# Flamingo-style cosine cross-attention block with routed and shared expert feed-forward

A Trainium2 kernel in raw Bass, and a series of changes to it. Each change is traced through the code, then its result is given.

The kernel takes 4096 tokens in eight chunks of 512 columns: the tensor engine forms values, norms and dot products in PSUM banks, and the scalar, vector and GpSimd engines turn them into an attention term that is added to `X`. The normalised rows go to DRAM as `xrow` and as fp16 high and low halves in `xtd`, from which `XTC` is loaded for the shared expert. The shared weights in `SHST` are scaled and cut into two fp16 halves in `WS`, and the routed weights are cut likewise into `WR`. Each engine runs its own program, and named semaphores with explicit counts order every exchange between engines and with the DMA queues.

## The inputs

The reference program's inputs, by name, type and shape:

~~~text
x: float32 [16, 256, 256]
ctx_768: float32 [16, 256, 192]
g_xattn: float32 [1]
g_ffn: float32 [1]
L0_xattn_Wv: float32 [128, 256]
L0_xattn_bv: float32 [128]
L0_xattn_Wt: float32 [128, 192]
L0_xattn_bt: float32 [128]
L0_ffn_router_w: float32 [256, 16]
L0_ffn_expert_bias: float32 [16]
L0_ffn_shared_w1: float32 [1, 256, 1024]
L0_ffn_shared_w2: float32 [1, 256, 1024]
L0_ffn_shared_w3: float32 [1, 1024, 256]
L0_ffn_routed_w1: float32 [16, 256, 256]
L0_ffn_routed_w2: float32 [16, 256, 256]
L0_ffn_routed_w3: float32 [16, 256, 256]
~~~

## The kernel

This version passes the check below. Parts that the changes do not touch are left out, as marked.

~~~python
import concourse.bass as bass
from concourse import mybir
from contextlib import ExitStack
P = 128
def flamingo_block(nc, x, x_t, ctx_t, g_xattn, g_ffn, wv_t, bv, wt_t, bt, router_w, expert_bias,
                   shared_w1, shared_w2, shared_w3, routed_w1, routed_w2, routed_w3, out):
    F32, F16, I32, U32 = mybir.dt.float32, mybir.dt.float16, mybir.dt.int32, mybir.dt.uint32
    ALU = mybir.AluOpType
    ACT = mybir.ActivationFunctionType
    AX = mybir.AxisListType
    ds = bass.ds
    B, S, D = x.shape
    TOK = B * S
    NT = TOK // P
    CW = 512
    TPC = CW // P
    NC = TOK // CW
    KD = D // P
    TD = ctx_t.shape[0]
    KT = TD // 2
    H = wv_t.shape[1]
    E = router_w.shape[1]
    SH = shared_w1.shape[2]
    J = SH // P
    RH = routed_w1.shape[2]
    PARTS = 2
    PR = P // PARTS
    NRUN = -(-((2 * TOK + E * (PR - 1)) // PR) // PARTS)
    NRUN += NRUN % 2
    NBLK = -(-NRUN // 8) * 8
    NW = NBLK // 4
    WE = 2 * KD * RH + (RH // P) * D
    WH = WE // 2
    W3E = 2 * KD * RH
    WSH = 2 * KD * SH + J * D
    W3S = 2 * KD * SH
    WSCALE = 64.0
    LN_EPS = 1e-5
    INV_EPS = 1e8
    TINY = 1e-30
    x_tiles = x.rearrange("b s d -> (b s) d").rearrange("(t p) d -> p t d", p=P)
    out_tiles = out.rearrange("b s d -> (b s) d").rearrange("(t p) d -> p t d", p=P)
    xrow = nc.dram_tensor("xrow", (TOK, D), F32, kind="Internal").ap()
    xtd = nc.dram_tensor("xtd", (NC * P, 2 * KD * CW), F16, kind="Internal").ap()
    yrow = nc.dram_tensor("yrow", (NRUN * P, D), F32, kind="Internal").ap()
    xrow_tiles = xrow.rearrange("(t p) d -> p t d", p=P)
    ctx = ExitStack()
    with ctx:
        def sb(name, shape, dt):
            return ctx.enter_context(nc.sbuf_tensor(name, shape, dt))
        def sem(name):
            return ctx.enter_context(nc.semaphore(name))
        X = sb("X", [P, NT, D], F32)
        WR = sb("WR", [P, E * 2 * WE], F16)
        WS = sb("WS", [P, 2, WSH], F16)
        XTC = sb("XTC", [P, 2, 2, KD, CW], F16)
        GS = sb("GS", [P, 2, 2, CW], F16)
        SIL = sb("SIL", [P, 2, CW], F32)
        G = sb("G", [P, 2, CW], F32)
        STAGE = sb("STAGE", [P, 2, WE], F32)
        ROWS = sb("ROWS", [P, 8, D], F32)
        XG = ROWS[:, 0:4, :]
        YS = ROWS[:, 4:8, :]
        YG = ROWS[:, :, :].rearrange("p (t k) d -> p t k d", k=2)
        rows_row = ROWS[:, :, :].rearrange("p a b -> p (a b)")
        RAMP_P, RAMP_B = rows_row[:, 0:P], rows_row[:, P:P + NBLK]
        NUMBERS = rows_row[:, 256:256 + NT]
        LOWF, HIGHF = (rows_row[:, at:at + 2 * NT].rearrange("p (k t) -> p k t", k=2) for at in (288, 352))
        LOWS = rows_row[:, 512:1024].bitcast(F16).rearrange("p (u k t n) -> p u k t n", u=2, k=2, t=2)
        HIGHS = rows_row[:, 1024:1024 + 4 * NBLK].bitcast(F16).rearrange("p (u k t n) -> p u k t n", u=2, k=2, t=2)
        XTB = sb("XTB", [P, 4, 2, KD, P], F16)
        GT = sb("GT", [P, 2, 2, RH // P, P], F16)
        ident = sb("ident", [P, P], F32)
        before = sb("before", [P, P], F32)
        ones = sb("ones", [P, P], F32)
        wv = sb("wv", [P, KD, H], F32)
        wt_all = sb("wt", [P, 2, H], F32)
        wt = wt_all[0:KT]
        rw = sb("rw", [P, KD, 2 * E], F32)
        LTS = sb("LTS", [P, P], F32)
        btc = sb("btc", [P, 1], F32)
        bias16 = sb("bias16", [P, E], F32)
        gates_in = sb("gates_in", [P, 2], F32)
# ... lines 84 to 118 left out
        SHST = arena([WSH])
        TT = arena([TOK])
        SQT = arena([2, CW])
        XT01 = arena([2 * KD, CW])
        VT = arena([CW])
        SQV = arena([CW])
        M = arena([TPC, D])
        SLOT = 2 * WE
        arena_at[0] = E * SLOT - 2 * 2 * TOK
        CTX_FROM = -(-arena_at[0] // SLOT)
        CTX = arena([2, TOK])
        rows_f = ROWS[:, :, :].rearrange("p a b -> p (a b)").rearrange("p (s k n) -> p s k n", s=2, k=KD)
        XT = [XT01[:, 0:KD, :], XT01[:, KD:2 * KD, :], rows_f[:, 0], rows_f[:, 1], SIL[:, :, :], G[:, :, :]]
        SDROW = GS[:, :, :, :].rearrange("p a b n -> p (a b n)").bitcast(F32)
        BVR = GT[:, :, :, :, :].rearrange("p a b k n -> p (a b k n)").bitcast(F32)[:, 0:H]
# ... lines 134 to 137 left out
        XHL = stage_f[:, TPC * D + KD * CW:TPC * D + 2 * KD * CW].bitcast(F16)\
# ... lines 139 to 143 left out
        SCS = arena([NT, E])
        SEL = arena([NT, E])
        EQ = arena([NT, E])
        RE = arena([NT, E])
        OH0 = arena([NT, E])
        OH1 = arena([NT, E])
        OHS = arena([NT, E])
        INCA = arena([NT // 2 + NT, E])
        INCB = arena([NT // 2 + NT, E])
        PA = arena([NT, E])
        PB = arena([NT, E])
        UNDER = -(-arena_at[0] // SLOT)
        assert UNDER * SLOT <= 2 * WSH
        def raw_slot(k):
            return WR[:, k * SLOT:(k + 1) * SLOT].bitcast(F32)
        CUT_ORDER = [(e - 1, raw_slot(e)) for e in range(CTX_FROM, E)] + [(E - 1, STAGE[:, 0, :])]
        EARLY = len(CUT_ORDER) - 1
        CUT_ORDER += [(e - 1, raw_slot(e)) for e in range(UNDER + 1, CTX_FROM - 1)] + [(CTX_FROM - 2, STAGE[:, 1, :])]
        LATE = len(CUT_ORDER)
        CUT_ORDER += [(e - 1, raw_slot(e)) for e in range(1, UNDER)] + [(UNDER - 1, STAGE[:, 0, :])]
        assert sorted(e for e, _ in CUT_ORDER) == list(range(E))
        OH = [OH0, OH1]
# ... lines 166 to 179 left out
        bank = [ctx.enter_context(nc.psum_tensor(f"bank{i}", [P, CW], F32)) for i in range(8)]
        HIDDEN = ((bank[2], bank[5]), (bank[0], bank[1]))
        ROW_BANKS = ((3, 4), (3, 4), (6, 3), (4, 6), (3, 4), (6, 7), (3, 4), (6, 7))
        def shared_acc(c, i):
            return bank[ROW_BANKS[c][i // 2]][:, (i % 2) * D:(i % 2 + 1) * D]
        XB = (bank[2], bank[5])
        GB = (bank[3], bank[6])
        YB = (bank[4], bank[7])
        GATED = ((GS[:, 0, 0, :], GS[:, 0, 1, :]), (GS[:, 1, 0, :], GS[:, 1, 1, :]),
# ... lines 189 to 194 left out
        ld_x = [sem(f"ld_x{i}") for i in range(4)]
        ld_shared = sem("ld_shared")
        ld_bias = sem("ld_bias")
        pool_apart = sem("pool_apart")
        dve_apart = sem("dve_apart")
        c_mem = sem("c_mem")
        c_ready = sem("c_ready")
        ws_hi = sem("ws_hi")
        ws_lo = sem("ws_lo")
        tanh_done = sem("tanh_done")
        tgs_done = sem("tgs_done")
        t_mm = sem("t_mm")
        t_sq = sem("t_sq")
        t_norm = sem("t_norm")
        t_sqrt = sem("t_sqrt")
        rt_ready = sem("rt_ready")
        ve1_ready = sem("ve1_ready")
        sd1_ready = sem("sd1_ready")
        clip1_ready = sem("clip1_ready")
        bv4_ready = sem("bv4_ready")
        sdrow_zero = sem("sdrow_zero")
        sd_t = sem("sd_t")
        sdrow_ready = sem("sdrow_ready")
        cs_mm = sem("cs_mm")
        wv_ready = sem("wv_ready")
        ld_xt = [sem(f"ld_xt{c}") for c in range(NC)]
# ... lines 221 to 286 left out
        b_glo = sem("b_glo")
        b_y = sem("b_y")
        b_yev = sem("b_yev")
        st_y = [sem(f"st_y{i}") for i in range(4)]
        yg = [sem(f"yg{i}") for i in range(4)]
        cmb = sem("cmb")
        st_out = sem("st_out")
        NSMALL = 3 * 16
        CTX_PARTS = (0, CW, 2 * CW, 4 * CW, 6 * CW, 8 * CW)
        WP = WSH // NC
        LAST = NC - 1
        HW = CW // 2
        NORM_TILES = ((0, NT // 4), (NT // 4, NT))
        FILL = 8
        NCA = NC // 2
        NSA = NCA * J
        def blocks_in_slot(u):
            return (NRUN - u + 3) // 4
        EX = 4
        NSE = NSA + EX
        POOL_FROM, POOL_TO = 2, NSE - 2
        TABLE_FROM = 2 * J - 1
        def based(c):
            return c + 1 if c < NCA else c + 2
        CUTS = [0] * (J + 5) + [2, 1] * 10 + [1] * 2 + [0]
        assert len(CUTS) == NSE and sum(CUTS) == 2 * E
        FIRST, LEFT = NSE + 4, NC * J - 1 - (NSE + 4)
        TILES = {FIRST + q: (q + 1) * NT // LEFT - q * NT // LEFT for q in range(LEFT)}
        assert sum(TILES.values()) == NT
        def odd_half(w, b):
            e = (w >> (4 * (b % 4 + 2))) & (E - 1)
            return WR[:, :].rearrange("p (e h n) -> p e h n", e=E, h=2)[:, ds(e, 1), :, :]\
                .rearrange("p a h n -> p (a h) n")
        block = ctx.enter_context(nc.Block())
        @block.sync
        def _(sp):
# ... lines 323 to 325 left out
            def load_xt(c):
                sp.dma_start(XT[c % 6], xt_k[:, :, c * CW:(c + 1) * CW]).then_inc(ld_xt[c], 16)
            ctx_k = ctx_t.rearrange("(k p) n -> p k n", p=KT)
            def load_ctx(i):
                part = slice(CTX_PARTS[i], CTX_PARTS[i + 1])
                sp.dma_start(CTX[0:KT, :, part], ctx_k[:, :, part]).then_inc(ld_ctx[i], 16)
            def load_x(i):
                sp.dma_start(X[:, i * (NT // 4):(i + 1) * (NT // 4), :],
                             x_tiles[:, i * (NT // 4):(i + 1) * (NT // 4), :]).then_inc(ld_x[i], 16)
# ... lines 335 to 359 left out
                    .then_inc(ld_raw[m], 16)
            def store_chunk(c):
                sp.wait_ge(xl2, c + 1)
                sp.dma_start(xrow_tiles[:, ds(c * TPC, TPC), :], XL2).then_inc(st_rows, 16)
                sp.wait_ge(hl2, c + 1)
                sp.dma_start(xtd[ds(c * P, P), :], XHL.rearrange("p a k n -> p (a k n)")).then_inc(st_xt, 16)
            for c in (6, 7):
                sp.wait_ge(v_mm, c - 5)
                load_xt(c)
            with sp.Fori(0, 3) as c:
                store_chunk(c)
            sp.wait_ge(st_xt, 3 * 16)
            for u in range(2):
                sp.dma_start(XTC[:, u, :, :, :].rearrange("p a k n -> p (a k n)"),
                             xtd[u * P:(u + 1) * P, :]).then_inc(ld_xtc[u], 16)
            with sp.Fori(3, NC) as c:
                store_chunk(c)
            sp.wait_ge(st_rows, NC * 16)
            sp.wait_ge(st_xt, NC * 16)
            sp.wait_ge(t_mm, NC)
            for m in range(EARLY):
                load_raw(m)
            sp.wait_ge(added, 2 * NC)
            sp.wait_ge(r_mm, NC)
            for m in range(EARLY, LATE):
# ... lines 385 to 390 left out
            def store_block(i, u):
                sp.wait_ge(b_yev, i * 4 + (u + 1))
                sp.dma_start(yrow[ds(i * (4 * P) + u * P, P), :], YS[:, u, :]).then_inc(st_y[u], 16)
            with sp.Fori(0, NRUN // 4) as i:
                for u in range(4):
# ... lines 396 to 402 left out
            for c in range(LAST):
                sp.wait_ge(s_base, based(c))
                sp.wait_ge(cmb, c * (2 * TPC) + 2 * TPC)
                sp.dma_start(out_tiles[:, ds(c * TPC, TPC), :], X[:, ds(c * TPC, TPC), :]).then_inc(st_out, 16)
            for h in range(2):
                sp.wait_ge(s_base, based(LAST) + h)
# ... lines 409 to 414 left out
        def _(pool):
            pool.memset(rw[:, :, :], 0.0).then_inc(rw_pad, 1)
            pool.memset(ident[:, :], 0.0).then_inc(c_mem, 1)
            pool.memset(before[:, :], 1.0).then_inc(c_mem, 1)
            pool.memset(ones[:, :], 1.0)
# ... lines 420 to 423 left out
            pool.affine_select(out=before[:, :], in_=before[:, :], compare_op=ALU.is_ge, fill=0.0,
                               base=-1, pattern=[[1, P]], channel_multiplier=-1).then_inc(c_ready, 1)
            pool.iota(row_iota[:, :], pattern=[[1, PARTS]], base=0, channel_multiplier=PARTS,
                      allow_small_or_imprecise_dtypes=True)
# ... lines 428 to 432 left out
            pool.iota(rev[:, :], pattern=[[-1, E]], base=E, channel_multiplier=0,
                      allow_small_or_imprecise_dtypes=True).then_inc(c_ready, 1)
            pool.memset(SDROW, 0.0).then_inc(sdrow_zero, 1)
            pool.wait_ge(ld_small, NSMALL)
            pool.tensor_tensor(BV4, ident[:, 0:TPC].unsqueeze(2).to_broadcast([P, TPC, H]),
                               BVR.unsqueeze(1).to_broadcast([P, TPC, H]), ALU.mult).then_inc(bv4_ready, 1)
            def cut(c):
                pool.wait_ge(x2t, c * 2 + 2)
                pool.sem_inc(pool_apart, 1)
                pool.tensor_tensor(XHL[:, 1], X2T, XHL[:, 0], ALU.subtract).then_inc(hl2, 1)
            def add_attention(c):
                for u in range(2):
                    pool.wait_ge(cos_done, c * 2 + (u + 1))
                    xs = X[:, ds(c * TPC + 2 * u, 2), :]
                    pool.tensor_tensor(xs, xs, M[:, 2 * u:2 * u + 2, :], ALU.add).then_inc(added, 1)
# ... lines 448 to 495 left out
        def _(act):
# ... lines 497 to 502 left out
            act.dma_start(bias16[:, :], expert_bias.partition_broadcast(P)).then_inc(ld_bias, 16)
            act.wait_ge(c_ready, 1)
            act.preload_act_table(ACT.Tanh)
            act.wait_ge(ld_gates, 32)
# ... lines 507 to 516 left out
            def deviation1(i):
                tiles = slice(*NORM_TILES[i])
                act.wait_ge(ve1_ready, i + 1)
                act.activation(tmp1[:, tiles], var1[:, tiles], ACT.Sqrt).then_inc(sd1_ready, 1)
            def deviation_rows(i):
                act.wait_ge(sd_t, i + 1)
                for b, at, n in (((3, 0, 2 * P),), ((3, 2 * P, 2 * P), (4, 4 * P, 4 * P)))[i]:
                    last = act.activation(SDROW[0:TPC, at:at + n], bank[b][0:TPC, at % CW:at % CW + n], ACT.Copy)
                last.then_inc(sdrow_ready, 1)
            def lead_v(c, first=False):
                act.wait_ge(v_mm, c + 1)
                if not first:
                    act.wait_ge(n_mm, c)
                act.activation(SQV, bank[5][:, :], ACT.Square).then_inc(v_sqr, 1)
                if not first:
                    act.wait_ge(dot, c * 2)
                act.activation(VT, bank[5][:, :], ACT.Copy, scale=tg[:, 0:1]).then_inc(v_sq, 1)
            def lead_norm(c, first=False):
                act.wait_ge(n_mm, c + 1)
                if not first:
                    act.wait_ge(rv_ready, c)
                act.activation(vn[:, :], bank[2][:, 0:TPC], ACT.Sqrt).then_inc(vn_sq, 1)
            def scales(c, first=False):
                act.wait_ge(rv_ready, c + 1)
                act.wait_ge(rb, c + 1)
                for u in range(2):
                    if not first:
                        act.wait_ge(added, c * 2 + (u - 1))
                    for i in range(2):
                        last = act.activation(M[:, 2 * u + i, :], bank[6][:, u * D:(u + 1) * D], ACT.Copy,
                                              scale=rv[:, 2 * u + i:2 * u + i + 1])
                    last.then_inc(m_ready, 1)
            def lag(c, first=False):
                for u in range(2):
                    act.wait_ge(t2, c * 2 + (u + 1))
                    if u == 0 and not first:
                        act.wait_ge(lt_mm, c)
                        act.wait_ge(hl2, c)
                        act.wait_ge(st_xt, c * 16)
                    half = bank[3 + u][:, :].rearrange("p (k n) -> p k n", k=KD)
                    act.activation(X2T[:, :, u * D:(u + 1) * D], half, ACT.Copy).then_inc(x2f, 1)
                    act.activation(XHL[:, 0, :, u * D:(u + 1) * D], half, ACT.Copy).then_inc(x2t, 1)
            def logits(c, at, first=False):
                act.wait_ge(lt_mm, c + 1)
                if not first:
                    act.wait_ge(r_mm, c)
                act.activation(LTS[:, :], at, ACT.Copy).then_inc(lt_out, 1)
            def weights_hi(c):
                act.activation(WS[:, 0, ds(c * WP, WP)], SHST[:, ds(c * WP, WP)], ACT.Copy, scale=WSCALE)\
                    .then_inc(ws_hi, 1)
            def deviation(c):
                act.wait_ge(s2_aggr, c + 1)
                act.activation(sd2[:, :], mv2[:, :, 1], ACT.Sqrt, bias=eps[:, :]).then_inc(sd2_ready, 1)
            text(0)
            text(1)
            text(2)
            text(3)
            deviation1(0)
            text(4)
            text(5)
# ... lines 577 to 579 left out
            lead_v(0, True)
            text(7)
            act.wait_ge(t_norm, NC)
            act.activation(tn[:, :], bank[2][:, 0:NT], ACT.Sqrt).then_inc(t_sqrt, 1)
            lead_norm(0, True)
            scales(0, True)
            deviation1(1)
            lead_v(1)
            deviation_rows(1)
            lead_norm(1)
            deviation(0)
            scales(1)
            lag(0, True)
            act.wait_ge(ld_shared, 48)
            weights_hi(0)
            weights_hi(1)
            lead_v(2)
            logits(0, bank[1][:, 0:P], True)
            lead_norm(2)
            deviation(1)
            weights_hi(2)
            with act.Fori(2, LAST) as c:
                scales(c)
                lag(c - 1)
                lead_v(c + 1)
                logits(c - 1, bank[1][:, 0:P])
                lead_norm(c + 1)
                deviation(c)
                weights_hi(c + 1)
            scales(LAST)
            lag(LAST - 1)
            def silu(n, j, first=False):
                a = j % 2
                act.wait_ge(s_h, n + 1)
                if not first:
                    act.wait_ge(s_g, n - 1)
                act.activation(SIL[:, a, :], HIDDEN[a][0][:, :], ACT.Silu, scale=1.0 / WSCALE).then_inc(s_sil, 1)
            def hidden_hi(n, j):
                a = j % 2
                act.wait_ge(s_g, n + 1)
                if n >= 3:
                    act.wait_ge(s_y, n - 2)
                act.activation(GATED[n % 3][0], G[:, a, :], ACT.Copy).then_inc(s_ghi, 1)
            def routed_hi(m, h):
                e, raw = CUT_ORDER[m]
# ... lines 625 to 628 left out
                act.activation(WR[:, e * SLOT + h * WH:e * SLOT + (h + 1) * WH], raw[:, h * WH:(h + 1) * WH],
                               ACT.Copy, scale=WSCALE).then_inc(w_hi, 1)
            act.preload_act_table(ACT.Silu)
            silu(0, 0, True)
# ... lines 633 to 668 left out
            def r_silu(b, u, first=False):
                act.wait_ge(b_h, b + 1)
                if not first:
                    act.wait_ge(b_g, b - 1)
                act.activation(SIL[:, u, 0:RH], bank[u][:, 0:RH], ACT.Silu, scale=1.0 / WSCALE).then_inc(b_sil, 1)
            def g_hi(b, u, first=False):
                act.wait_ge(b_tg, b + 1)
# ... lines 676 to 679 left out
            def odd_second(b, w, first=False):
                if not first:
                    act.wait_ge(b_y, b - 1)
                act.activation(W3[:, b % 2], odd_half(w, b)[:, :, W3E:WE], ACT.Copy).then_inc(odd_w3, 1)
            act.wait_ge(s_g, NSE)
            x_hi(0)
# ... lines 686 to 710 left out
            for h in range(2):
                part = slice(h * HW, (h + 1) * HW)
                act.activation(SIL[:, a, part], HIDDEN[a][0][:, part], ACT.Silu, scale=1.0 / WSCALE).then_inc(s_sil, 1)
            act.wait_ge(s_y, n - 2)
            for h in range(2):
                part = slice(h * HW, (h + 1) * HW)
                act.wait_ge(s_g, n + 1 + h)
                act.activation(GATED[n % 3][0][:, part], G[:, a, part], ACT.Copy).then_inc(s_ghi, 1)
        @block.vector
        def _(dve):
            own1 = [0]
            def link1(ins):
                own1[0] += 1
                ins.then_inc(s1, 1)
                dve.wait_ge(s1, own1[0])
            def statistics(g):
                dve.wait_ge(ld_x[g], 16)
                for t in range(g * (NT // 4), (g + 1) * (NT // 4)):
                    last = dve.bn_stats(st[:, t, :], X[:, t, :])
                link1(last)
            def variances(i):
                tiles = slice(*NORM_TILES[i])
                dve.tensor_tensor(gsum[:, tiles], st[:, tiles, 1], st[:, tiles, 4], ALU.subtract)
                link1(dve.tensor_tensor(var1[:, tiles], st[:, tiles, 2], st[:, tiles, 5], ALU.add))
                dve.tensor_scalar(gsum[:, tiles], gsum[:, tiles], 0.5, None, ALU.mult)
                link1(dve.tensor_scalar(var1[:, tiles], var1[:, tiles], 1.0 / D, LN_EPS, ALU.mult, ALU.add))
                link1(dve.tensor_tensor(rstd1[:, tiles], gsum[:, tiles], gsum[:, tiles], ALU.mult))
                dve.tensor_tensor(var1[:, tiles], var1[:, tiles], rstd1[:, tiles], ALU.add).then_inc(ve1_ready, 1)
            def inverse_deviations(i):
                tiles = slice(*NORM_TILES[i])
                dve.wait_ge(sd1_ready, i + 1)
                link1(dve.reciprocal(rstd1[:, tiles], tmp1[:, tiles]))
                dve.tensor_scalar(clip1[:, tiles], rstd1[:, tiles], INV_EPS, None, ALU.mult).then_inc(clip1_ready, 1)
            def inverse_norm(c, first=False):
                dve.wait_ge(vn_sq, c + 1)
                if not first:
                    dve.wait_ge(m_ready, c * 2)
                dve.tensor_scalar(vn[:, :], vn[:, :], TINY, None, ALU.max).then_inc(rv_own, 1)
                dve.wait_ge(rv_own, c + 1)
                dve.reciprocal(rv[:, :], vn[:, :]).then_inc(rv_ready, 1)
            def attend(c):
                for u in range(2):
                    dve.wait_ge(dot, c * 2 + (u + 1))
                    dve.wait_ge(m_ready, c * 2 + (u + 1))
                    for i in range(2):
                        last = dve.scalar_tensor_tensor(out=M[:, 2 * u + i, :], in0=M[:, 2 * u + i, :],
                                                        scalar=clip1[:, ds(c * TPC + (2 * u + i), 1)],
                                                        in1=bank[u][:, i * D:(i + 1) * D],
                                                        op0=ALU.min, op1=ALU.mult)
                    last.then_inc(cos_done, 1)
            def statistics2(c):
                for u in range(2):
                    dve.wait_ge(added, c * 2 + (u + 1))
                    dve.sem_inc(dve_apart, 1)
                    for i in range(2):
                        last = dve.bn_stats(st2[:, 2 * u + i, :],
                                            X[:, ds(c * TPC + (2 * u + i), 1), :].rearrange("p a n -> p (a n)"))
                last.then_inc(s2, 1)
# ... lines 769 to 782 left out
                    last = dve.tensor_scalar(XL2[:, k, :],
                                             X[:, ds(c * TPC + k, 1), :].rearrange("p a n -> p (a n)"),
                                             mv2[:, k, 0:1], rs2[:, k:k + 1], ALU.subtract, ALU.mult)
                last.then_inc(xl2, 1)
            def weights_lo(c):
                dve.wait_ge(ws_hi, c + 1)
                dve.scalar_tensor_tensor(out=WS[:, 1, ds(c * WP, WP)], in0=SHST[:, ds(c * WP, WP)], scalar=WSCALE,
                                         in1=WS[:, 0, ds(c * WP, WP)], op0=ALU.mult, op1=ALU.subtract)\
                    .then_inc(ws_lo, 1)
            statistics(0)
            variances(0)
            dve.wait_ge(tanh_done, 1)
            dve.tensor_scalar(tgs[:, :], tg[:, 1:2], 1.0 / WSCALE, None, ALU.mult).then_inc(tgs_done, 1)
            dve.wait_ge(cs_mm, 1)
            for k in range(KD):
                last = dve.scalar_tensor_tensor(out=wv[:, k, :], in0=bank[6][:, 0:H], scalar=-1.0 / D, in1=wv[:, k, :],
                                                op0=ALU.mult, op1=ALU.add)
            last.then_inc(wv_ready, 1)
            inverse_deviations(0)
            statistics(1)
            statistics(2)
            statistics(3)
            variances(1)
            dve.wait_ge(t_sqrt, 1)
            link1(dve.tensor_scalar(tn[:, :], tn[:, :], TINY, None, ALU.max))
            dve.reciprocal(rt[:, :], tn[:, :]).then_inc(rt_ready, 1)
            inverse_norm(0, True)
            dve.wait_ge(clip1_ready, 1)
            attend(0)
            statistics2(0)
            deviations2(0)
            inverse_deviations(1)
            inverse_norm(1)
            dve.wait_ge(clip1_ready, 2)
            normalise2(0, True)
            with dve.Fori(1, LAST - 1) as c:
                attend(c)
# ... lines 820 to 833 left out
            def link(ins):
                own[0] += 1
                ins.then_inc(r, 1)
                dve.wait_ge(r, own[0])
            def over_tiles(a):
                return a.unsqueeze(1).to_broadcast([P, NT, E])
            def over_experts(a):
                return a.unsqueeze(2).to_broadcast([P, NT, E])
            PADT = NT // 2
            PADE = E // 2
            def rows_flat(a):
                return a.rearrange("p a b -> p (a b)")
            def prepare():
                dve.memset(INCA[:, 0:PADT, :], 0.0)
                dve.memset(INCB[:, 0:PADT, :], 0.0)
                dve.memset(ea[:, 0:PADE], 0.0)
                dve.memset(eb[:, 0:PADE], 0.0)
            def selection_scores():
                dve.wait_ge(ld_bias, 16)
                dve.wait_ge(c_ready, 2)
                dve.wait_ge(sig, 1)
                link(dve.tensor_tensor(SEL, SCS, over_tiles(bias16[:, :]), ALU.add))
            def choose(k):
                link(dve.tensor_reduce(m1[:, :], SEL, AX.X, ALU.max))
                link(dve.tensor_tensor(EQ, SEL, over_experts(m1[:, :]), ALU.is_equal))
            def choose_lowest(k):
                link(dve.tensor_tensor(RE, EQ, over_tiles(rev[:, :]), ALU.mult))
                link(dve.tensor_reduce(rm[:, :], RE, AX.X, ALU.max))
                link(dve.tensor_tensor(OH[k], over_experts(rm[:, :]), over_tiles(rev[:, :]), ALU.is_equal))
            def exclude_first():
                link(dve.scalar_tensor_tensor(out=SEL, in0=OH[0], scalar=-1e30, in1=SEL,
                                              op0=ALU.mult, op1=ALU.add))
# ... lines 866 to 870 left out
            def take_totals():
                dve.wait_ge(rank, 2)
                link(dve.tensor_copy(rows_flat(INCA[:, PADT:PADT + NT, :]), bank[7][:, :]))
            def sum_tiles(src, dst, step):
                link(dve.tensor_tensor(dst[:, PADT:PADT + NT, :], src[:, PADT:PADT + NT, :],
                                       src[:, PADT - step:PADT - step + NT, :], ALU.add))
# ... lines 877 to 897 left out
            def slots_of_choice(k):
                link(dve.tensor_tensor(EQ, OH[k], PA, ALU.mult))
                link(dve.tensor_reduce(gsum[:, :], EQ, AX.X, ALU.add))
                link(dve.tensor_copy(posi[:, k, :], gsum[:, :]))
# ... lines 902 to 907 left out
            def columns(g):
# ... lines 909 to 919 left out
                dve.tensor_tensor(high, high, NUMBERS[:, tiles].unsqueeze(1).unsqueeze(3).to_broadcast([P, 2, 2, NBLK]),
                                  ALU.mult).then_inc(columns_ready, 1)
            def token_numbers():
                dve.wait_ge(summed, NT // 2)
                dve.tensor_scalar(idx[:, :], bank[7][:, 0:NBLK], float(TOK // 2), None, ALU.add).then_inc(idx_ok, 1)
            def block_experts(ends):
                for s in range(PARTS):
# ... lines 927 to 930 left out
            def block_words():
                dve.wait_ge(word_mm, 1)
                dve.tensor_copy(blk_word[:, :], bank[6][0:1, 0:PARTS * NW]).then_inc(routed_ok, 1)
# ... lines 934 to 944 left out
            def add_routed(t, slot, count, chunks):
# ... lines 946 to 948 left out
                for k in range(2):
                    if k == 1:
                        dve.wait_ge(cmb, t * 2 + 1)
                    dve.scalar_tensor_tensor(out=xs, in0=YG[:, slot, k, :], scalar=gate[:, k, ds(t, 1)],
                                             in1=xs, op0=ALU.mult, op1=ALU.add).then_inc(cmb, 1)
            def gate_hidden(n, j, first=False, pool=None):
                a = j % 2
                dve.wait_ge(s_sil, n + 1)
                if not first:
                    dve.wait_ge(s_ghi, n - 1)
                if pool is not None:
                    dve.wait_ge(s_glo0, pool)
                elif not first:
                    dve.wait_ge(s_glo, n - 1 if n - 2 < POOL_FROM else n - 1 - (POOL_TO - POOL_FROM))
                dve.scalar_tensor_tensor(out=G[:, a, :], in0=HIDDEN[a][1][:, :], scalar=1.0 / WSCALE,
                                         in1=SIL[:, a, :], op0=ALU.mult, op1=ALU.mult).then_inc(s_g, 1)
            def hidden_lo(n, j):
                a = j % 2
                dve.wait_ge(s_ghi, n + 1)
                hi, lo = GATED[n % 3]
                dve.tensor_tensor(lo, G[:, a, :], hi, ALU.subtract).then_inc(s_glo, 1)
            def routed_lo(m, h):
                e, raw = CUT_ORDER[m]
# ... lines 972 to 977 left out
                    .then_inc(w_lo, 1)
            attend(LAST)
            statistics2(LAST)
            gate_hidden(0, 0, True)
            deviations2(LAST)
            normalise2(LAST)
            gate_hidden(1, 1, True)
            hidden_lo(0, 0)
            hidden_lo(1, 1)
            prepare()
            gate_hidden(2, 0)
            gate_hidden(3, 1)
            selection_scores()
            choose(0)
            gate_hidden(4, 0, pool=1)
            choose_lowest(0)
            exclude_first()
            gate_hidden(5, 1, pool=2)
            choose(1)
            gate_hidden(6, 0, pool=3)
            choose_lowest(1)
            dve.tensor_tensor(OHS, OH[0], OH[1], ALU.add).then_inc(ohs_ready, 1)
            gate_hidden(7, 1, pool=4)
            take_totals()
            sum_tiles(INCA, INCB, 1)
# ... lines 1003 to 1035 left out
            def x_lo(b):
                dve.wait_ge(b_xhi, b + 1)
                dve.tensor_tensor(XTB[:, b % 4, 1], XB[b % 2][:, 0:KD * P].rearrange("p (k n) -> p k n", k=KD),
                                  XTB[:, b % 4, 0], ALU.subtract).then_inc(b_xlo, 1)
            def gated(b, u, first=False):
                dve.wait_ge(b_sil, b + 1)
                if not first:
                    dve.wait_ge(b_tg, b - 1)
                dve.scalar_tensor_tensor(out=G[:, u, 0:RH], in0=bank[u][:, RH:2 * RH], scalar=1.0 / WSCALE,
                                         in1=SIL[:, u, 0:RH], op0=ALU.mult, op1=ALU.mult).then_inc(b_g, 1)
            def g_lo(b, u):
                dve.wait_ge(b_ghi, b + 1)
                dve.tensor_tensor(GT[:, u, 1], GB[u][:, 0:RH].rearrange("p (k n) -> p k n", k=RH // P),
                                  GT[:, u, 0], ALU.subtract).then_inc(b_glo, 1)
            def rows(b):
                u = b % 4
# ... lines 1052 to 1055 left out
            def odd_first(b, w, first=False):
                if not first:
                    dve.wait_ge(b_h, b - 1)
                dve.tensor_copy(W12[:, b % 2], odd_half(w, b)[:, :, 0:W3E]).then_inc(odd_w12, 1)
# ... lines 1060 to 1121 left out
        def _(pe):
            pe.wait_ge(c_ready, 1)
            for i in range(FILL):
                pe.matmul(bank[7][:, 0:P], ident[:, :], ones[:, :], start=True, stop=True)
# ... lines 1126 to 1145 left out
            def column_sums():
                for k in range(KD):
                    last = pe.matmul(bank[6][:, 0:H], ones[:, :], wv[:, k, :], start=(k == 0), stop=(k == KD - 1))
                last.then_inc(cs_mm, 1)
            def deviation_rows(i):
                pe.wait_ge(sd1_ready, i + 1)
                for c in ((0, 1), range(2, NC))[i]:
                    last = pe.transpose(bank[3 + c // 4][0:TPC, c % 4 * P:(c % 4 + 1) * P],
                                        tmp1[:, c * TPC:(c + 1) * TPC], ident[:, :])
                last.then_inc(sd_t, 1)
            def values(c, first=False):
                pe.wait_ge(ld_xt[c], 16)
                if first:
                    pe.wait_ge(wv_ready, 1)
                    pe.wait_ge(bv4_ready, 1)
                else:
                    pe.wait_ge(v_sq, c)
                for k in range(KD):
                    pe.matmul(bank[5][:, :], wv[:, k, :], XT[c % 6][:, k, :], start=(k == 0), stop=False,
                              skip_group_check=True)
                pe.wait_ge(sdrow_ready, 1 if c < 2 else 2)
                for i in range(TPC):
                    last = pe.matmul(bank[5][:, i * P:(i + 1) * P], BV4[:, i, :], SDROW[:, c * P:(c + 1) * P],
                                     start=False, stop=(i == TPC - 1), skip_group_check=True)
                last.then_inc(v_mm, 1)
            def row_norms(c, first=False):
                if first:
                    pe.wait_ge(rt_ready, 1)
                else:
                    pe.wait_ge(m_ready, c * 2)
                for i in range(TPC):
                    last = pe.matmul(bank[6][:, i * P:(i + 1) * P], rt[:, ds(c * TPC + i, 1)].to_broadcast([P, P]),
                                     ident[:, :], start=True, stop=True)
                last.then_inc(rb, 1)
            def v_norms(c, first=False):
                pe.wait_ge(v_sqr, c + 1)
                pe.wait_ge(t_sqrt, 1) if first else pe.wait_ge(vn_sq, c)
                for k in range(TPC):
                    last = pe.matmul(bank[2][:, k:k + 1], SQV[:, k * P:(k + 1) * P], ones[:, 0:1],
                                     start=True, stop=True)
                last.then_inc(n_mm, 1)
            def dots(c, first=False, logits=None):
                pe.wait_ge(v_sq, c + 1)
                for u in range(2):
                    if not first:
                        pe.wait_ge(cos_done, c * 2 + (u - 1))
                    if u == 1 and logits is not None:
                        pe.wait_ge(lt_out, logits + 1)
                    for i in range(2):
                        last = pe.matmul(bank[u][:, i * D:(i + 1) * D], VT[:, (2 * u + i) * P:(2 * u + i + 1) * P],
                                         TT[:, ds(c * CW + u * S, S)], start=True, stop=True)
                    last.then_inc(dot, 1)
            def transpose2(c):
                pe.wait_ge(xl2, c + 1)
                for u in range(2):
                    if c == 0:
                        pe.wait_ge(sdrow_ready, 2)
                    else:
                        pe.wait_ge(x2t, c * 2 + (u - 1))
                    for k in range(KD):
                        for i in range(2):
                            last = pe.transpose(bank[3 + u][:, k * D + i * P:k * D + (i + 1) * P],
                                                XL2[:, 2 * u + i, k * P:(k + 1) * P], ident[:, :])
                    last.then_inc(t2, 1)
            def router(c, at):
                pe.wait_ge(x2f, c * 2 + 2)
                for k in range(KD):
                    for i in range(TPC):
                        last = pe.matmul(at[32 * i:32 * i + 32, :], rw[:, k, :], X2T[:, k, i * P:(i + 1) * P],
                                         start=(k == 0), stop=(k == KD - 1), tile_position=(0, 32 * i))
                last.then_inc(lt_mm, 1)
            def router_rows(c):
                pe.wait_ge(lt_out, c + 1)
                pe.matmul(bank[7][:, ds(c * (TPC * E), TPC * E)], LTS[:, :],
                          ident[:, :].rearrange("p (i s) -> p i s", s=32)[:, :, 0:E],
                          start=True, stop=True).then_inc(r_mm, 1)
# ... lines 1222 to 1230 left out
            text(6)
            values(0, True)
            text(7)
            t_norms(LAST)
            dots(0, True)
            v_norms(0, True)
            row_norms(0, True)
            values(1)
            deviation_rows(1)
            row_norms(1)
            v_norms(1)
            dots(1)
            values(2)
            transpose2(0)
            pe.wait_ge(cos_done, 4)
            router(0, bank[1][:, 0:P])
            v_norms(2)
            row_norms(2)
            for c in range(2, LAST):
                router_rows(c - 2)
                dots(c, logits=c - 2)
                transpose2(c - 1)
                values(c + 1)
                pe.wait_ge(cos_done, c * 2 + 2)
                router(c - 1, bank[1][:, 0:P])
                v_norms(c + 1)
                row_norms(c + 1)
            dots(LAST, logits=LAST - 2)
            router_rows(LAST - 2)
            transpose2(LAST - 1)
            def ranks():
                pe.wait_ge(ohs_ready, 1)
                pe.matmul(bank[6][:, :], before[:, :], OHS.rearrange("p a b -> p (a b)"), start=True, stop=True)\
                    .then_inc(rank, 1)
                pe.wait_ge(sig, 1)
                pe.matmul(bank[7][:, :], ones[:, :], OHS.rearrange("p a b -> p (a b)"), start=True, stop=True)\
                    .then_inc(rank, 1)
# ... lines 1268 to 1297 left out
                elif half == 0 and c > NCA + 1:
                    pe.wait_ge(s_base, based(c - 2))
            def shared_rows(n, j, half=None):
                if isinstance(n, int) and POOL_FROM <= n < POOL_TO:
                    pe.wait_ge(s_glo0, n + 1 - POOL_FROM)
                elif isinstance(n, int) and n < POOL_FROM:
                    pe.wait_ge(s_glo, n + 1)
                else:
                    pe.wait_ge(s_glo, n + (1 - (POOL_TO - POOL_FROM) + (half or 0)))
                at = W3S + j * D
                for i in range(TPC) if half is None else (2 * half, 2 * half + 1):
                    if j == 0 and n > 0 and i % 2 == 0:
                        banks_free(n, i // 2)
                    acc = shared_acc(n // J, i)
                    for m, (gx, wx) in enumerate(((0, 0), (0, 1), (1, 0))):
                        last = pe.matmul(acc, GATED[n % 3][gx][:, i * P:(i + 1) * P], WS[:, wx, at:at + D],
                                         start=(n in (NSE, n - j) and m == 0 and i % 2 == 0),
                                         stop=((j == J - 1 or n == NSE - 1) and m == 2),
                                         skip_group_check=True)
# ... lines 1317 to 1327 left out
            def late_rows(n):
                shared_rows(n, n % J)
# ... lines 1330 to 1343 left out
            hidden(0, 0, 0, first=True, load=16)
            pe.wait_ge(m_ready, 2 * NC)
            router(LAST - 1, bank[6][:, 0:P])
            pe.wait_ge(cos_done, 2 * NC)
# ... lines 1348 to 1359 left out
            LAST_WORD = (NRUN - 1) // 4 * 4 - 2
            def experts(i):
                w = pe.value_load(blk_word[0:1, ds(i, 1)])
                return [(w >> (4 * k)) & (E - 1) for k in range(6)]
            def weights(e, at, n):
                return WR[:, :].rearrange("p (e n) -> p e n", e=E)[:, ds(e, 1), at:at + n]\
                    .rearrange("p a n -> p (a n)")
# ... lines 1367 to 1447 left out
_INS = ["x", "x_t", "ctx_t", "g_xattn", "g_ffn", "wv_t", "bv", "wt_t", "bt", "router_w", "expert_bias",
        "shared_w1", "shared_w2", "shared_w3", "routed_w1", "routed_w2", "routed_w3"]
def kernel(x, ctx_768, g_xattn, g_ffn, L0_xattn_Wv, L0_xattn_bv, L0_xattn_Wt, L0_xattn_bt, L0_ffn_router_w,
# ... lines 1451 to 1463 left out
    for name, a in zip(_INS, given):
        a = np.ascontiguousarray(a)
        arrays[f"in_{name}"] = a
        args.append(nc.dram_tensor(f"in_{name}", a.shape, mybir.dt.from_np(a.dtype), kind="ExternalInput").ap())
    args.append(nc.dram_tensor("out", tuple(x.shape), mybir.dt.float32, kind="ExternalOutput").ap())
# ... lines 1469 to 1472 left out
~~~

## The check

Each version is built for the chip and then run in the instruction-level simulator with its race detector on. The run must end, and the outputs must be finite and agree with the reference within bounds. A version can fail by a data race (a PSUM bank conflict among them), a semaphore race, a deadlock, NaN or inf, wrong values, a read of memory that it has not written, or a refusal by the build. The simulator fills memory that was never written with NaN and refuses most reads of bytes that still belong to an earlier tile.

## Change 1, to the kernel above

~~~diff
--- before.py
+++ after.py
@@ -293,7 +293,7 @@
         st_out = sem("st_out")
         NSMALL = 3 * 16
         CTX_PARTS = (0, CW, 2 * CW, 4 * CW, 6 * CW, 8 * CW)
-        WP = WSH // NC
+        WP = W3S // NC
         LAST = NC - 1
         HW = CW // 2
         NORM_TILES = ((0, NT // 4), (NT // 4, NT))
@@ -366,13 +366,13 @@
             for c in (6, 7):
                 sp.wait_ge(v_mm, c - 5)
                 load_xt(c)
-            with sp.Fori(0, 3) as c:
+            with sp.Fori(0, 4) as c:
                 store_chunk(c)
             sp.wait_ge(st_xt, 3 * 16)
             for u in range(2):
                 sp.dma_start(XTC[:, u, :, :, :].rearrange("p a k n -> p (a k n)"),
                              xtd[u * P:(u + 1) * P, :]).then_inc(ld_xtc[u], 16)
-            with sp.Fori(3, NC) as c:
+            with sp.Fori(4, NC) as c:
                 store_chunk(c)
             sp.wait_ge(st_rows, NC * 16)
             sp.wait_ge(st_xt, NC * 16)
~~~

The change sets `WP` from `W3S` instead of `WSH`, and splits the sync engine's `store_chunk` loops at 4 instead of 3. Two things are to be checked: whether the `XTC` loads read `xtd` rows only after the stores of those rows have landed, and whether every column of `WS` that `hidden` and `shared_rows` read has been written by `weights_hi` and `weights_lo`.

In `store_chunk(c)` the store to rows `c * P` of `xtd` adds 16 to `st_xt`; the two loads read rows 0 to 255, chunks 0 and 1. `sp.Fori(0, 4)` issues a fourth store before `sp.wait_ge(st_xt, 3 * 16)`. That store needs `hl2` at 4, hence `cut(3)` and `x2t` at 8, and `lag(3)` first waits for `st_xt` at 48. Three stores alone make up the 48, so the loads read landed rows.

`weights_hi` runs for 0, 1, 2 and, inside `act.Fori(2, LAST)`, for 3 to 7: eight pieces of `WP` columns. The assertion on `CUTS` gives J = 8, so SH is 1024; with D = 256, `W3S` is 4096 and `WSH` is 6144. `WP` falls from 768 to 512, and eight pieces end at column 4095. `weights_lo` cuts by the same `WP`.

`shared_rows(0, 0)` begins at `at = W3S + j * D`, column 4096, and its first matmul takes `WS[:, 0, 4096:4352]`. The conversion stopped one column short of it, so the tensor engine reads unwritten bytes of `WS`.

Verdict: it reads memory that it has not written, or goes out of bounds.

Result: the version read memory that it had not written, or went out of bounds.

~~~text
RuntimeError: Attempt to read data for sbuf tensor WS (id: 8) accessed memory that's uninitialized
~~~

## Change 2, to the kernel above

~~~diff
--- before.py
+++ after.py
@@ -5,6 +5,7 @@
 def flamingo_block(nc, x, x_t, ctx_t, g_xattn, g_ffn, wv_t, bv, wt_t, bt, router_w, expert_bias,
                    shared_w1, shared_w2, shared_w3, routed_w1, routed_w2, routed_w3, out):
     F32, F16, I32, U32 = mybir.dt.float32, mybir.dt.float16, mybir.dt.int32, mybir.dt.uint32
+    BF16 = mybir.dt.bfloat16
     ALU = mybir.AluOpType
     ACT = mybir.ActivationFunctionType
     AX = mybir.AxisListType
@@ -71,6 +72,11 @@
         XTB = sb("XTB", [P, 4, 2, KD, P], F16)
         GT = sb("GT", [P, 2, 2, RH // P, P], F16)
         ident = sb("ident", [P, P], F32)
+        ident_b = sb("ident_b", [P, P], BF16)
+        pick = sb("pick", [P, NT], BF16)
+        rt_parts = sb("rt_parts", [P, 3, NT], BF16)
+        rt_rest = sb("rt_rest", [P, NT], F32)
+        rt_rows = sb("rt_rows", [3 * NT, P], BF16)
         before = sb("before", [P, P], F32)
         ones = sb("ones", [P, P], F32)
         wv = sb("wv", [P, KD, H], F32)
@@ -208,6 +214,11 @@
         t_norm = sem("t_norm")
         t_sqrt = sem("t_sqrt")
         rt_ready = sem("rt_ready")
+        rt_own = sem("rt_own")
+        rt_split = sem("rt_split")
+        rt_turned = sem("rt_turned")
+        rt_rows_ready = sem("rt_rows_ready")
+        picks = sem("picks")
         ve1_ready = sem("ve1_ready")
         sd1_ready = sem("sd1_ready")
         clip1_ready = sem("clip1_ready")
@@ -586,6 +597,8 @@
             deviation1(1)
             lead_v(1)
             deviation_rows(1)
+            act.wait_ge(rt_turned, 1)
+            act.activation(rt_rows[:, :], bank[7][0:3 * NT, 0:P], ACT.Copy).then_inc(rt_rows_ready, 1)
             lead_norm(1)
             deviation(0)
             scales(1)
@@ -748,6 +761,16 @@
                 dve.tensor_scalar(vn[:, :], vn[:, :], TINY, None, ALU.max).then_inc(rv_own, 1)
                 dve.wait_ge(rv_own, c + 1)
                 dve.reciprocal(rv[:, :], vn[:, :]).then_inc(rv_ready, 1)
+            def split_rt():
+                dve.wait_ge(rt_ready, 1)
+                dve.tensor_copy(rt_parts[:, 0, :], rt[:, :]).then_inc(rt_own, 1)
+                dve.wait_ge(rt_own, 1)
+                dve.tensor_tensor(rt_rest[:, :], rt[:, :], rt_parts[:, 0, :], ALU.subtract).then_inc(rt_own, 1)
+                dve.wait_ge(rt_own, 2)
+                dve.tensor_copy(rt_parts[:, 1, :], rt_rest[:, :]).then_inc(rt_own, 1)
+                dve.wait_ge(rt_own, 3)
+                dve.tensor_tensor(rt_parts[:, 2, :], rt_rest[:, :], rt_parts[:, 1, :], ALU.subtract)\
+                    .then_inc(rt_split, 1)
             def attend(c):
                 for u in range(2):
                     dve.wait_ge(dot, c * 2 + (u + 1))
@@ -789,6 +812,10 @@
                 dve.scalar_tensor_tensor(out=WS[:, 1, ds(c * WP, WP)], in0=SHST[:, ds(c * WP, WP)], scalar=WSCALE,
                                          in1=WS[:, 0, ds(c * WP, WP)], op0=ALU.mult, op1=ALU.subtract)\
                     .then_inc(ws_lo, 1)
+            dve.wait_ge(c_ready, 1)
+            dve.tensor_copy(ident_b[:, :], ident[:, :])
+            link1(dve.tensor_tensor(pick[:, :], ident[:, 0:NT], ident[:, NT:2 * NT], ALU.add))
+            dve.tensor_tensor(pick[:, :], pick[:, :], ident[:, 2 * NT:3 * NT], ALU.add).then_inc(picks, 1)
             statistics(0)
             variances(0)
             dve.wait_ge(tanh_done, 1)
@@ -807,6 +834,7 @@
             link1(dve.tensor_scalar(tn[:, :], tn[:, :], TINY, None, ALU.max))
             dve.reciprocal(rt[:, :], tn[:, :]).then_inc(rt_ready, 1)
             inverse_norm(0, True)
+            split_rt()
             dve.wait_ge(clip1_ready, 1)
             attend(0)
             statistics2(0)
@@ -1177,6 +1205,14 @@
                     last = pe.matmul(bank[6][:, i * P:(i + 1) * P], rt[:, ds(c * TPC + i, 1)].to_broadcast([P, P]),
                                      ident[:, :], start=True, stop=True)
                 last.then_inc(rb, 1)
+            def row_norms_of_parts(c):
+                pe.wait_ge(rt_rows_ready, 1)
+                pe.wait_ge(m_ready, c * 2)
+                for i in range(TPC):
+                    t = c * TPC + i
+                    last = pe.matmul(bank[6][:, i * P:(i + 1) * P], pick[0:3 * NT, t:t + 1].to_broadcast([3 * NT, P]),
+                                     rt_rows[:, :], start=True, stop=True)
+                last.then_inc(rb, 1)
             def v_norms(c, first=False):
                 pe.wait_ge(v_sqr, c + 1)
                 pe.wait_ge(t_sqrt, 1) if first else pe.wait_ge(vn_sq, c)
@@ -1237,6 +1273,10 @@
             row_norms(0, True)
             values(1)
             deviation_rows(1)
+            pe.wait_ge(rt_split, 1)
+            pe.wait_ge(picks, 1)
+            pe.matmul(bank[7][0:3 * NT, 0:P], rt_parts[:, :, :].rearrange("p g t -> p (g t)"), ident_b[:, :],
+                      start=True, stop=True).then_inc(rt_turned, 1)
             row_norms(1)
             v_norms(1)
             dots(1)
~~~

The change splits `rt` into three bf16 parts, turns them through `bank[7]` into `rt_rows`, and defines `row_norms_of_parts` without calling it. Two things are to be checked: whether the new waits on `rt_split`, `picks` and `rt_turned` close no cycle among the engines, and whether `bank[7][0:3 * NT, 0:P]` holds nothing still needed and is read before `router_rows` writes that bank.

The vector engine reaches `split_rt()` after `inverse_norm(0, True)`, which needs `vn_sq` at 1 from `lead_norm(0, True)`, which needs `n_mm` at 1 from `v_norms(0, True)`. Each stands ahead of the new waits in its queue. The `rt_own` steps wait on the vector engine's own counts, and `picks` is raised before `statistics(0)`. `rt_turned` comes from the matmul directly behind the `rt_split` and `picks` waits; the scalar engine asks for it after `deviation_rows(1)`, whose `sd_t` the tensor engine raised just before. No wait points back.

The `FILL` matmuls on `bank[7]` are closed groups on the same queue, and `rt_split` follows `t_sqrt`, raised behind the scalar engine's `text(7)`. The new matmul fills 96 partitions by 128 columns, which the copy to `rt_rows` reads. `router_rows(0)` waits for `lt_out` at 1, raised by `logits(0, ...)` behind that copy in the scalar queue, a strict FIFO by the Trainium skill's page "PSUM — Partial Sum Buffer". The read comes before the overwrite.

Verdict: it passes the check.

Result: the version passed the check.

## Change 3, on top of change 2

This one passes the check and is taken as given; a later change starts from it.

~~~diff
--- before.py
+++ after.py
@@ -207,6 +207,8 @@
         c_ready = sem("c_ready")
         ws_hi = sem("ws_hi")
         ws_lo = sem("ws_lo")
+        ws3_hi = sem("ws3_hi")
+        ws3_lo = sem("ws3_lo")
         tanh_done = sem("tanh_done")
         tgs_done = sem("tgs_done")
         t_mm = sem("t_mm")
@@ -304,7 +306,7 @@
         st_out = sem("st_out")
         NSMALL = 3 * 16
         CTX_PARTS = (0, CW, 2 * CW, 4 * CW, 6 * CW, 8 * CW)
-        WP = WSH // NC
+        WP = W3S // NC
         LAST = NC - 1
         HW = CW // 2
         NORM_TILES = ((0, NT // 4), (NT // 4, NT))
@@ -377,13 +379,13 @@
             for c in (6, 7):
                 sp.wait_ge(v_mm, c - 5)
                 load_xt(c)
-            with sp.Fori(0, 3) as c:
+            with sp.Fori(0, 4) as c:
                 store_chunk(c)
             sp.wait_ge(st_xt, 3 * 16)
             for u in range(2):
                 sp.dma_start(XTC[:, u, :, :, :].rearrange("p a k n -> p (a k n)"),
                              xtd[u * P:(u + 1) * P, :]).then_inc(ld_xtc[u], 16)
-            with sp.Fori(3, NC) as c:
+            with sp.Fori(4, NC) as c:
                 store_chunk(c)
             sp.wait_ge(st_rows, NC * 16)
             sp.wait_ge(st_xt, NC * 16)
@@ -575,6 +577,9 @@
             def weights_hi(c):
                 act.activation(WS[:, 0, ds(c * WP, WP)], SHST[:, ds(c * WP, WP)], ACT.Copy, scale=WSCALE)\
                     .then_inc(ws_hi, 1)
+            def weights3_hi(j):
+                act.activation(WS[:, 0, ds(j * D + W3S, D)], SHST[:, ds(j * D + W3S, D)], ACT.Copy, scale=WSCALE)\
+                    .then_inc(ws3_hi, 1)
             def deviation(c):
                 act.wait_ge(s2_aggr, c + 1)
                 act.activation(sd2[:, :], mv2[:, :, 1], ACT.Sqrt, bias=eps[:, :]).then_inc(sd2_ready, 1)
@@ -602,25 +607,28 @@
             lead_norm(1)
             deviation(0)
             scales(1)
+            lead_v(2)
             lag(0, True)
+            lead_norm(2)
             act.wait_ge(ld_shared, 48)
             weights_hi(0)
+            logits(0, bank[1][:, 0:P], True)
+            deviation(1)
             weights_hi(1)
-            lead_v(2)
-            logits(0, bank[1][:, 0:P], True)
-            lead_norm(2)
-            deviation(1)
             weights_hi(2)
             with act.Fori(2, LAST) as c:
                 scales(c)
                 lag(c - 1)
                 lead_v(c + 1)
                 logits(c - 1, bank[1][:, 0:P])
+                weights3_hi(c - 2)
                 lead_norm(c + 1)
                 deviation(c)
                 weights_hi(c + 1)
             scales(LAST)
             lag(LAST - 1)
+            for j in range(LAST - 2, J):
+                weights3_hi(j)
             def silu(n, j, first=False):
                 a = j % 2
                 act.wait_ge(s_h, n + 1)
@@ -816,6 +824,11 @@
             dve.tensor_copy(ident_b[:, :], ident[:, :])
             link1(dve.tensor_tensor(pick[:, :], ident[:, 0:NT], ident[:, NT:2 * NT], ALU.add))
             dve.tensor_tensor(pick[:, :], pick[:, :], ident[:, 2 * NT:3 * NT], ALU.add).then_inc(picks, 1)
+            def weights3_lo(i):
+                dve.wait_ge(ws3_hi, 2 * i + 2)
+                at = slice(W3S + 2 * i * D, W3S + (2 * i + 2) * D)
+                dve.scalar_tensor_tensor(out=WS[:, 1, at], in0=SHST[:, at], scalar=WSCALE, in1=WS[:, 0, at],
+                                         op0=ALU.mult, op1=ALU.subtract).then_inc(ws3_lo, 1)
             statistics(0)
             variances(0)
             dve.wait_ge(tanh_done, 1)
@@ -1012,12 +1025,17 @@
             gate_hidden(1, 1, True)
             hidden_lo(0, 0)
             hidden_lo(1, 1)
-            prepare()
+            weights3_lo(0)
             gate_hidden(2, 0)
+            weights3_lo(1)
             gate_hidden(3, 1)
+            weights3_lo(2)
             selection_scores()
             choose(0)
             gate_hidden(4, 0, pool=1)
+            weights3_lo(3)
+            dve.wait_ge(ws3_lo, J // 2)
+            prepare()
             choose_lowest(0)
             exclude_first()
             gate_hidden(5, 1, pool=2)
@@ -1282,10 +1300,10 @@
             dots(1)
             values(2)
             transpose2(0)
+            v_norms(2)
+            row_norms_of_parts(2)
             pe.wait_ge(cos_done, 4)
             router(0, bank[1][:, 0:P])
-            v_norms(2)
-            row_norms(2)
             for c in range(2, LAST):
                 router_rows(c - 2)
                 dots(c, logits=c - 2)
@@ -1294,7 +1312,7 @@
                 pe.wait_ge(cos_done, c * 2 + 2)
                 router(c - 1, bank[1][:, 0:P])
                 v_norms(c + 1)
-                row_norms(c + 1)
+                row_norms_of_parts(c + 1)
             dots(LAST, logits=LAST - 2)
             router_rows(LAST - 2)
             transpose2(LAST - 1)
@@ -1344,6 +1362,8 @@
                     pe.wait_ge(s_glo, n + 1)
                 else:
                     pe.wait_ge(s_glo, n + (1 - (POOL_TO - POOL_FROM) + (half or 0)))
+                if n < J:
+                    pe.wait_ge(ws3_lo, j // 2 + 1)
                 at = W3S + j * D
                 for i in range(TPC) if half is None else (2 * half, 2 * half + 1):
                     if j == 0 and n > 0 and i % 2 == 0:
~~~

## Change 4, on top of change 3

~~~diff
--- before.py
+++ after.py
@@ -306,7 +306,7 @@
         st_out = sem("st_out")
         NSMALL = 3 * 16
         CTX_PARTS = (0, CW, 2 * CW, 4 * CW, 6 * CW, 8 * CW)
-        WP = W3S // NC
+        WP = WSH // NC
         LAST = NC - 1
         HW = CW // 2
         NORM_TILES = ((0, NT // 4), (NT // 4, NT))
@@ -379,13 +379,13 @@
             for c in (6, 7):
                 sp.wait_ge(v_mm, c - 5)
                 load_xt(c)
-            with sp.Fori(0, 4) as c:
+            with sp.Fori(0, 3) as c:
                 store_chunk(c)
             sp.wait_ge(st_xt, 3 * 16)
             for u in range(2):
                 sp.dma_start(XTC[:, u, :, :, :].rearrange("p a k n -> p (a k n)"),
                              xtd[u * P:(u + 1) * P, :]).then_inc(ld_xtc[u], 16)
-            with sp.Fori(4, NC) as c:
+            with sp.Fori(3, NC) as c:
                 store_chunk(c)
             sp.wait_ge(st_rows, NC * 16)
             sp.wait_ge(st_xt, NC * 16)
~~~

The change sets `WP` from `WSH` again and splits the `store_chunk` loops at 3 again, keeping `weights3_hi` and `weights3_lo`. Two things are to be checked: whether each `weights3_hi` write to `WS[:, 0]` is ordered against `weights_lo` reads of the same columns, and whether the `XTC` loads read only `xtd` rows whose stores have landed.

With `WP` at 768, `weights_hi(6)` and `weights_lo(6)` take `WS` columns 4608 to 5375. `weights3_hi(3)` writes 4864 to 5119 in trip c = 5, and `weights3_hi(4)` writes 5120 to 5375 in trip 6. No printed line of the scalar engine before the latter waits on `ws_lo`; whether other counts order that write after the read turns on lines left out, but an earlier pair is met first.

For `XTC`, `sp.Fori(0, 3)` issues three stores, and 3 * 16 is their full count, so rows 0 to 255 have landed.

The earlier pair lies within trip 5: `weights3_hi(3)`, `lead_norm(6)`, `deviation(5)`, `weights_hi(6)`. Both conversions write columns 4864 to 5119. `n_mm` at 7 reports `v_norms(6)`, which waits for `v_sqr` from `lead_v(6)` and for `vn_sq` at 6 from `lead_norm(5)`, both ahead of `weights3_hi(3)`; `rv_ready` at 6 and `s2_aggr` at 6 belong to chunk 5. `ws3_hi` is awaited only in `weights3_lo`, after the vector loop. The two writes are unordered, a data race to the detector; both store the same products, so a chip would keep the same bytes.

Verdict: it fails with a data race.

Result: the version failed with a data race.

~~~text
RaceCondition: Single-core race (core 0)
WRITE(WS) without proper synchronization with prior op WRITE(WS) which is Activation instruction #114, but this WRITE is only synchronized with Activation instructions through #111.
Prior Instruction I-1128 : ACT Activation out=[dt.float16@WS_set:R[Activation_tmp_1126][[12288, 128], [1, 256]]] in=[dt.float32@WR_set:R[Activation_tmp_1122][[24576, 128], [1, 256]], 0, 64, 0] func=ActivationFunctionType.Copy  update:S[ws3_hi]++1
Current Instruction I-1144 : ACT Activation out=[dt.float16@WS_set:R[Activation_tmp_1142][[12288, 128], [1, 768]]] in=[dt.float32@WR_set:R[Activation_tmp_1138][[24576, 128], [1, 768]], 0, 64, 0] func=ActivationFunctionType.Copy  update:S[ws_hi]++1
~~~

## Change 5, on top of change 2

~~~diff
--- before.py
+++ after.py
@@ -1285,7 +1285,7 @@
             pe.wait_ge(cos_done, 4)
             router(0, bank[1][:, 0:P])
             v_norms(2)
-            row_norms(2)
+            row_norms_of_parts(2)
             for c in range(2, LAST):
                 router_rows(c - 2)
                 dots(c, logits=c - 2)
@@ -1294,7 +1294,7 @@
                 pe.wait_ge(cos_done, c * 2 + 2)
                 router(c - 1, bank[1][:, 0:P])
                 v_norms(c + 1)
-                row_norms(c + 1)
+                row_norms_of_parts(c + 1)
             dots(LAST, logits=LAST - 2)
             router_rows(LAST - 2)
             transpose2(LAST - 1)
~~~

The change computes the row norms from chunk 2 onward with `row_norms_of_parts` in place of `row_norms`. Two things are to be checked: whether the product of `pick` and `rt_rows` puts each tile's `rt` values into `bank[6]` with enough precision, and whether the waits on `rt_rows_ready` and `m_ready` order those matmuls after the write of `rt_rows` and the earlier reads of `bank[6]`.

`rt_parts` holds `rt` rounded to bf16, the rounded remainder, and the remainder of that; three 8-bit significands cover fp32's 24 bits. The matmul with `ident_b` turns them, so row 32g + t of `rt_rows` is part g of tile t, unchanged by the copy to bf16. Column `t` of `pick` has ones at rows t, 32 + t and 64 + t. The product therefore adds the three parts in fp32 PSUM and puts `rt` of token n in column n on all 128 partitions, as `row_norms` did. Tiles 8 to 31 stay inside the 32 columns.

The copy that raises `rt_rows_ready` stands before `lead_norm(1)` and `scales(1)` in the scalar queue, and the tensor engine has already passed `picks`. For chunk 2, `m_ready` must be 4: `scales(0)` and `scales(1)` add 2 each, after their activations have read `bank[6]`. Each later chunk needs 2 more. `rb` still rises by 1 per chunk, the count that `scales(c)` awaits. The matmuls follow the write of `rt_rows` and every earlier read of the bank.

Verdict: it passes the check.

Result: the version passed the check.
